# A change to a kernel

A Trainium2 kernel in raw Bass. Each change is traced through the code before it is run; then its result is given, and at the end why.

## The inputs

From the reference program:

~~~python
kernel_name = 'mk_flamingo_gated_d4_seqx_r8_dc3a0c'
~~~

The reference program's inputs, by name, type and shape:

~~~text
x: float32 [8, 128, 128]
ctx_1024: float32 [8, 128, 128]
_lenS2: int32 [8]
mask_BxSxS2_bf0: bool [8, 128, 128]
mask_BxSxS2_ik0: int32 [8, 128, 128]
g_xattn: float32 [4]
g_ffn: float32 [4]
L0_xattn_Wq: float32 [16, 64, 128]
L0_xattn_Wk: float32 [16, 64, 128]
L0_xattn_Wv: float32 [16, 64, 128]
L0_xattn_Wo: float32 [128, 1024]
L0_ffn_w_gate: float32 [512, 128]
L0_ffn_w_up: float32 [512, 128]
L0_ffn_w_down: float32 [128, 512]
L1_xattn_w_q: float32 [128, 128]
L1_xattn_w_k: float32 [128, 128]
L1_xattn_w_v: float32 [128, 128]
L1_xattn_w_o: float32 [128, 128]
L1_xattn_b_o: float32 [128]
L1_ffn_Wg: float32 [128, 8]
L1_ffn_W1: float32 [8, 128, 512]
L1_ffn_b1: float32 [8, 512]
L1_ffn_W2: float32 [8, 512, 128]
L1_ffn_b2: float32 [8, 128]
L2_xattn_W: float32 [128, 128]
L2_xattn_b: float32 [128]
L2_ffn_W_fc: float32 [512, 128]
L2_ffn_ln_w: float32 [512]
L2_ffn_ln_b: float32 [512]
L2_ffn_W_proj: float32 [128, 512]
L3_xattn_w_q: float32 [128, 128]
L3_xattn_b_q: float32 [128]
L3_xattn_w_k: float32 [128, 128]
L3_xattn_b_k: float32 [128]
L3_xattn_w_v: float32 [128, 128]
L3_xattn_b_v: float32 [128]
L3_xattn_w_o: float32 [128, 128]
L3_xattn_b_o: float32 [128]
L3_ffn_norm1_w: float32 [128]
L3_ffn_w1: float32 [512, 128]
L3_ffn_act_scale: float32 [1]
L3_ffn_act_bias: float32 [1]
L3_ffn_norm2_w: float32 [512]
L3_ffn_w2: float32 [128, 512]
~~~

## The kernel

This version passes the check below. Parts that the changes do not touch are left out, as marked.

~~~python
from contextlib import ExitStack
import concourse.bass as bass
from concourse import mybir
F32 = mybir.dt.float32
BF16 = mybir.dt.bfloat16
I32 = mybir.dt.int32
U8 = mybir.dt.uint8
U32 = mybir.dt.uint32
ALU = mybir.AluOpType
ACT = mybir.ActivationFunctionType
AX = mybir.AxisListType
P = 128
B = 8
N = B * P
H = 16
DK0 = 64
DK = P // H
GH = 4
G = H // GH
VW = DK + 1
VW0 = DK0 + 1
F = 512
FT = F // P
NE = 8
# ... lines 25 to 32 left out
LN_EPS = 1e-5
STATS = 6
# ... lines 35 to 44 left out
TERNARY = ["gateT", "upT", "downT", "fcT", "projT", "w1T", "w2T"]
class Item:
    def __init__(self, b, rep):
        self.b, self.rep, self.k = b, rep, rep % 2
    def back(self, n):
        return Item(self.b - n, self.rep - n) if self.rep - n >= 0 else None
class Event:
    def __init__(self, sem, per, base):
        self.sem, self.per, self.base = sem, per, base
    def at(self, item, j=None):
        return self.per * item.b + (self.base + (self.per if j is None else j))
def steps_of(offsets):
    last = max(at + B + LAG[n] for n, at in offsets.items())
    return [("steps", [(n, t - at) for n, at in offsets.items() if 0 <= t - at < B + LAG[n]]) for t in range(last)]
# ... lines 59 to 66 left out
def walk(eng, plan, stages, before={}, after={}, run=lambda layer, fn, it, *args: fn(it, *args)):
# ... lines 68 to 75 left out
    def slot(layer, s, entries, loop=None):
# ... lines 77 to 82 left out
    def single(layer, s, loop=None):
# ... lines 84 to 86 left out
    for what in plan:
        if what[0] == "steps":
            for at in what[1]:
                before.get(at, lambda: None)()
            for n in range(SLOTS):
                for _ in turns(*[slot(layer, s, stages[layer][n]) for layer, s in what[1] if layer in stages]):
                    pass
            for at in what[1]:
                after.get(at, lambda: None)()
        elif what[1] in stages:
            _, layer, first, passes = what
            if eng is None:
                for s in range(first, first + 2 * passes):
                    single(layer, s)
            else:
                with eng.Fori(0, passes) as i:
                    for s in range(first, first + 2):
                        single(layer, s, i)
# ... lines 105 to 116 stand in the diff
            return ctx.enter_context(nc.sbuf_tensor(name, shape, dt))
        def sem(name):
            return ctx.enter_context(nc.semaphore(name))
        shared = {}
        def events(layer, **per):
            out = {}
            for name, n in per.items():
                key = f"{KIND[layer]}_{name}"
# ... lines 125 to 128 left out
        col = {}
        packed = []
        for n, pack in enumerate(PACKS):
            tile = sb(f"pack{n}", [P, sum(pack.values())])
            packed.append(tile)
            at = 0
# ... lines 135 to 138 left out
        ctxT = col["ctxT"].rearrange("p (b t) -> p b t", b=B)
        ctx_tok = col["ctx"].rearrange("p (b d) -> p b d", b=B)
        ident = col["ident"]
# ... lines 142 to 156 left out
        va_1 = sb("va_1", [P, B, H, VW])
        va_3 = sb("va_3", [P, B, H, VW])
        stats = [sb(f"stats{n}", [P, 2, STATS]) for n in range(2)]
        mv = [sb(f"mv{n}", [P, 2, 2]) for n in range(2)]
        stats_h = sb("stats_h", [P, 2, STATS])
        mv_h = sb("mv_h", [P, 2, 2])
# ... lines 163 to 172 stand in the diff
        rden = sb("rden", [P, 2, H])
        o_n = sb("o_n", [P, 2, H * DK0])
        oT = sb("oT", [P, 2, H * DK0])
        minus_half = sb("minus_half", [P, 1])[:, 0:1]
        minus_magic = sb("minus_magic", [P, 1])[:, 0:1]
        xm = sb("xm", [P, 2, P])
# ... lines 179 to 181 left out
        hid = sb("hid", [P, 2, F])
        hid2 = sb("hid2", [P, 2, F])
        sg = sb("sg", [P, 2, F])
        hqT = sb("hqT", [P, 2, F], BF16)
        tern = {n: sb(f"t_{n}", [P, F], F32 if n in ("fcT", "projT") else BF16) for n in TERNARY}
# ... lines 187 to 190 left out
        projw = sb("projw", [P, F])
# ... lines 192 to 211 left out
        bank = [ctx.enter_context(nc.psum_tensor(f"bank{i}", [P, 512], F32)) for i in range(8)]
        S_BANK, T_BANK, O_BANK, R_BANK = (0, 1), (2, 3), (4, 5), (6, 7)
# ... lines 214 to 237 left out
        att = dict(ln=3, rs=2, xt=1, xt_sb=1, scores=G, shifted=2 * G, probs=G, probsT=G, probsT_sb=G, pv=G, y=1, resid=1)
        ffn = dict(ln=3, rs=2, xt=1, xt_sb=1, ht=1, ht_sb=1, y=1, resid=1)
        E = {
# ... lines 241 to 264 left out
        for a in (A0, A1, A3):
            for g in range(G):
                emptied[a, f"s{g}"] = ("shifted", 2 * g + 2)
                emptied[a, f"t{g}"] = ("probsT_sb", g + 1)
                emptied[a, f"pv{g}"] = ("norm", 2 * g + 2 if a == A0 else 2)
        for a in (A1, A3):
            emptied[a, "xt"] = ("xt_sb", 1)
            emptied[a, "q"] = ("q_sb", G)
            emptied[a, "ot"] = ("ot_sb", 1)
            emptied[a, "y"] = ("resid", 1)
        for t in range(FT):
            emptied[MOE, f"h{t}"] = ("gelu", t + 1)
        def wait(eng, layer, name, item, j=None):
# ... lines 278 to 283 stand in the diff
        block = ctx.enter_context(nc.Block())
        @block.sync
        def _(sp):
            cut = sum(PACK_FIRST.values()) - N
            sp.dma_start(packed[0][:, 0:cut], packs[0][:, 0:cut]).then_inc(loaded[0], 16)
            sp.dma_start(packed[0][:, cut:], packs[0][:, cut:]).then_inc(loaded[5], 16)
# ... lines 290 to 309 left out
            wait(sp, A0, "y", Item(B - 1, B - 1))
# ... lines 311 to 317 left out
            for e in range(NE):
                wait(sp, MOE, "y_sb", Item(e, e))
                sp.dma_start(yrows[e, 0:SLOT, :].rearrange("(p c) d -> p (c d)", c=SC), y_out[0:SP_, e % 2, :]
                             ).then_inc(y_stored[e % 2], 16)
                if e + EXPERT_BUFS < NE:
                    wait(sp, MOE, "y", Item(e, e))
                    load_expert(e + EXPERT_BUFS)
            wait(sp, F3, "resid", Item(B - 1, B - 1))
            sp.dma_start(out_d, col["x"]).then_inc(stored, 16)
            sp.wait_ge(stored, 16)
        @block.gpsimd
        def _(pool):
            pool.memset(minus_half, -0.5).then_inc(pool_const, 1)
            for k in range(2):
                pool.memset(kz[:, k, :], 0.0).then_inc(cleared, 1)
                pool.memset(va0[:, k, :, DK0:VW0], 1.0).then_inc(cleared, 1)
# ... lines 334 to 338 left out
            pool.tensor_copy(identb[:, :], ident).then_inc(pool_const, 1)
            pool.tensor_copy(onesb[:, :], ones).then_inc(pool_const, 1)
            def masks():
                pool.wait_ge(loaded[2], 16)
                pool.tensor_copy(utrib[:, :], col["utri"]).then_inc(pool_const, 1)
                pool.wait_ge(mask1_loaded, 16)
                pool.tensor_scalar(neg1[:, :, :], mask1_i32[:, :, :], 0.0, NEG, ALU.is_equal, ALU.mult).then_inc(pool_const, 1)
# ... lines 346 to 348 left out
                pool.tensor_scalar(qneg[:, :], lens_f[:, :], col["piota"], NEG, ALU.is_le, ALU.mult).then_inc(pool_const, 1)
                pool.wait_ge(pool_const, 7)
                for b in range(B):
                    pool.tensor_scalar(neg2[:, b, :], col["kiota"], lens_f[:, b:b + 1], qneg[:, b:b + 1], ALU.is_ge,
                                       ALU.mult).then_inc(pool_const, 1)
            def inverse_root(it, layer, name, out, src, scale, eps):
                ev = E[layer][name]
                pool.tensor_scalar(out, src, scale, eps, ALU.mult, ALU.add).then_inc(ev.sem, 1)
                pool.wait_ge(ev.sem, ev.at(it, 1))
                pool.tensor_tensor(out, out, minus_half, ALU.pow).then_inc(ev.sem, 1)
            def rs(it, layer):
                wait(pool, layer, "ln", it, 2)
# ... lines 361 to 367 stand in the diff
            def weigh(it):
                wait(pool, F3, "biased", it)
                wait(pool, F3, "ht", it.back(2))
                pool.tensor_tensor(hid2[:, it.k, :], hid[:, it.k, :], col["nw2"], ALU.mult).then_inc(E[F3]["hw"].sem, 1)
            def mask_keys(it, layer, kT):
                if it.rep == 0:
                    pool.wait_ge(kv_act, 2 if layer == A1 else 6)
                    if layer == A1:
                        pool.wait_ge(rows_zeroed, 48)
                    else:
                        wait(pool, MOE, "y", Item(NE - 1, NE - 1))
                n = K4_BUFS[layer]
                wait(pool, layer, "scores", it.back(n))
                pool.tensor_tensor(k4[layer][:, it.b % n, :].rearrange("p (h t) -> p h t", h=GH),
                                   kT[:, bass.ds(it.b, 1), :].to_broadcast([P, GH, P]),
                                   col["hmask"].rearrange("p (h a) -> p h a", a=1).to_broadcast([P, GH, P]),
                                   ALU.mult).then_inc(E[layer]["k4"].sem, 1)
            def scatter(it):
                wait(pool, ROUTE, "row", it)
# ... lines 387 to 391 left out
            def fetch(b):
                for j in range(TOPK):
                    pool.indirect_dma_start(y_got[:, b, j, :], None, yrows_d,
                                            bass.IndirectOffsetOnAxis(ap=row_of[:, b, j:j + 1], axis=0)
# ... lines 396 to 401 left out
            def fetch_ahead(it):
                if it.rep + 2 < B:
                    fetch(it.rep + 2)
            stages = {
                A0: [[(0, rs, A0)], [], [], []],
                F0: [[(0, rs, F0)], [], [], []],
# ... lines 408 to 414 stand in the diff
            walk(pool, PLAN, stages, before={(A2, 0): first_fetches}, after={(A0, 1): masks})
        @block.scalar
        def _(act):
            def evac(dst, src, layer, name, **kw):
                act.activation(dst, src, ACT.Identity if kw else ACT.Copy, **kw).then_inc(E[layer][name].sem, 1)
            def xt_sb(it, layer):
                wait(act, layer, "xt", it)
                evac(xnT[SIDE[layer]][:, it.k, :], bank[R_BANK[0]][:, 0:P], layer, "xt_sb")
            def exps(it, layer, g):
                wait(act, layer, "shifted", it, 2 * g + 2)
                act.activation(prob[:, g % 2, :], prob[:, g % 2, :], ACT.Exp,
                               scale=float(DK0 if layer == A0 else DK) ** -0.5).then_inc(E[layer]["probs"].sem, 1)
            def probsT_sb(it, layer, g):
                wait(act, layer, "probsT", it, g + 1)
                evac(probT[:, g % 2, :], bank[T_BANK[g % 2]][:, :], layer, "probsT_sb")
            def k_sb(it, c):
                wait(act, A0, "kps", it, c + 1)
                kv = kz[:, it.k, :].rearrange("p (t a n) -> p t a n", t=8, a=2)
                src = bank[R_BANK[0]][:, :].rearrange("p (t n) -> p t n", t=4)
                for a in range(2):
                    evac(kv[64 * a:64 * a + 64, 4 * c:4 * c + 4, a, :], src[64 * a:64 * a + 64], A0, "k_sb")
            def q_sb0(it, c):
                wait(act, A0, "qps", it, c + 1)
                evac(qT[:, it.k, 512 * c:512 * c + 512], bank[R_BANK[1]][:, :], A0, "q_sb")
            def q_sb(it, layer):
                wait(act, layer, "q", it)
                for g in range(G):
                    mine = slice(GH * DK * g, GH * DK * g + GH * DK)
                    kw = dict(bias=col["bq_3"][mine]) if layer == A3 else {}
# ... lines 444 to 458 stand in the diff
            def hq_sb(it, layer):
                wait(act, layer, "ht", it)
                evac(hqT[:, it.k, :], bank[bank_of_ht[layer]][:, :], layer, "ht_sb", bias=minus_magic)
            def half_gate(it):
                wait(act, F0, "gate", it)
                wait(act, F0, "quant", it)
                wait(act, F0, "hid", it.back(2))
                act.activation(sg[:, it.k, :], bank[T_BANK[0]][:, :], ACT.Tanh, scale=qs[:, it.k, 3:4]
                               ).then_inc(E[F0]["tanh"].sem, 1)
                evac(hid[:, it.k, :], bank[T_BANK[0]][:, :], F0, "gate_sb", scale=qs[:, it.k, 3:4])
            def up_sb(it):
                wait(act, F0, "up", it)
                wait(act, F0, "ht", it.back(2))
                evac(hid2[:, it.k, :], bank[bank_of_up[F0]][:, :], F0, "up_sb", scale=qs[:, it.k, 4:5])
            def relu3(it):
                k = it.k
                wait(act, F3, "up", it)
                wait(act, F3, "quant", it)
                act.activation(sg[:, k, :], bank[bank_of_up[F3]][:, :], ACT.Relu, scale=qs[:, k, 3:4]
# ... lines 478 to 480 left out
            def hid3(it):
                k = it.k
                wait(act, F3, "hw", it.back(2))
                wait(act, F3, "squared", it)
                act.activation(hid[:, k, :], sg[:, k, :], ACT.Identity, bias=col["act_sb"][:, 1:2],
                               scale=col["act_sb"][:, 0:1]).then_inc(E[F3]["biased"].sem, 1)
                wait(act, F3, "rh", it.back(2))
                wait(act, F3, "biased", it)
                act.activation(sg[:, k, :], hid[:, k, :], ACT.Square, accum_out=hs[:, k, 0:1]
# ... lines 490 to 499 stand in the diff
                    wait(act, MOE, "h", it, t + 1)
                    act.activation(hT[:, it.k, t, :], bank[t][:, 0:SLOT], ACT.Gelu_apprx_tanh,
                                   bias=expert[it.b % EXPERT_BUFS][:, F + t:F + t + 1]).then_inc(E[MOE]["gelu"].sem, 1)
            def kv_sb(n, c):
                kT, va = ((kT_1, va_1), (kT_3, va_3))[n]
                kw = dict(bias=col["bk_3"]) if n else {}
                half = slice(4 * (c % 2), 4 * (c % 2) + 4)
# ... lines 507 to 510 left out
                else:
                    act.activation(va[:, half, :, 0:DK], bank[c][:, :].rearrange("p (b h n) -> p b h n", b=4, h=H),
# ... lines 513 to 516 left out
            def prepare():
                act.wait_ge(loaded[0], 16)
                act.activation(tanh_g[:, :], col["gates"], ACT.Tanh).then_inc(gates_ready, 1)
                for c in range(4):
                    kv_sb(0, c)
            def route_exp():
                act.wait_ge(route_dve, 1)
                act.activation(w_tok[:, :, :], w_tok[:, :, :], ACT.Exp).then_inc(route_act, 1)
            def attention(layer):
                return [
                    [(2, exps, layer, 3), (2, probsT_sb, layer, 2)],
                    [(3, ot_sb, layer), (1, exps, layer, 0), (2, probsT_sb, layer, 3)],
                    [(1, exps, layer, 1), (1, probsT_sb, layer, 0), (0, xt_sb, layer)],
                    [(1, exps, layer, 2), (1, probsT_sb, layer, 1), (0, q_sb, layer)]]
            stages = {
                A0: [[(2, exps, A0, 3), (2, probsT_sb, A0, 2), (0, k_sb, 0), (0, kv3_sb, 0)],
                     [(1, exps, A0, 0), (2, probsT_sb, A0, 3), (0, k_sb, 1), (0, kv3_sb, 1)],
                     [(0, xt_sb, A0), (1, exps, A0, 1), (1, probsT_sb, A0, 0), (0, q_sb0, 0), (0, kv3_sb, 2)],
                     [(1, exps, A0, 2), (1, probsT_sb, A0, 1), (0, q_sb0, 1), (0, kv3_sb, 3)]],
                F0: [[(1, up_sb)], [], [None, None, (0, xq_sb, F0), (1, hq_sb, F0)], [None, (0, half_gate)]],
# ... lines 537 to 544 stand in the diff
            act.wait_ge(prep_dve, 1)
            act.wait_ge(cleared, 7)
            prepare()
            walk(act, PLAN, stages, before={(MOE, 0): route_exp})
        @block.tensor
        def _(pe):
            def before_in_bank(layer, piece, b):
                mine = bank_of(layer, piece, b)
                here = order.index((layer, piece, b))
                return next((p for p in reversed(order[:here]) if bank_of(*p) == mine), None)
            def claim(it, layer, piece):
                found = before_in_bank(layer, piece, it.rep)
# ... lines 557 to 560 left out
                if pl != layer:
                    wait(pe, pl, name, Item(pb, pb), j)
# ... lines 563 to 567 left out
                    assert pl == layer and E[layer][name].at(Item(pb, pb), j) > 0
                wait(pe, layer, name, Item(it.b + (pb - it.rep), pb), j)
            def bank_of(layer, piece, b):
                k = b % 2
                if layer == MOE:
                    return int(piece[1]) if piece[0] == "h" else {"xt": R_BANK[0], "y": O_BANK[k]}[piece]
                if layer in (A0, A1, A3):
                    if piece[0] == "s":
                        return S_BANK[int(piece[1]) % 2]
                    if piece[0] == "t":
                        return T_BANK[int(piece[1]) % 2]
                    if piece.startswith("pv"):
                        return O_BANK[int(piece[2]) % 2 if layer == A0 else k]
# ... lines 581 to 587 stand in the diff
                        "y": bank_of_y[layer]}[piece]
            def xt(it, layer):
                wait(pe, layer, "ln" if layer not in (F0, F3) else "quant", it)
                claim(it, layer, "xt")
                src = xn_all[:, it.b, :] if layer == ROUTE else (xm if layer in (F0, F3) else xn[SIDE[layer]])[:, it.k, :]
                pe.transpose(bank[R_BANK[0]][:, 0:P], src, ident).then_inc(E[layer]["xt"].sem, 1)
            def scores(it, layer, g):
                claim(it, layer, f"s{g}")
                out = bank[S_BANK[g % 2]]
                neg = {A0: neg0, A1: neg1, A3: None}[layer]
# ... lines 598 to 617 left out
            def probsT(it, layer, g):
                wait(pe, layer, "probs", it, g + 1)
# ... lines 620 to 622 left out
                mm_.then_inc(E[layer]["probsT"].sem, 1)
            def pv(it, layer, g):
                wait(pe, layer, "probsT_sb", it, g + 1)
# ... lines 626 to 639 left out
                mm_.then_inc(E[layer]["pv"].sem, 1)
            def proj0(it, which, c):
                piece = f"{which}{c}"
                if which == "q" and c == 0:
                    wait(pe, A0, "xt_sb", it)
# ... lines 645 to 655 left out
            def ot0(it, c):
                wait(pe, A0, "norm", it, 4 * c + 4)
                piece = f"ot{c}"
# ... lines 659 to 662 left out
                mm_.then_inc(E[A0]["ot"].sem, 1)
            def y0(it):
                wait(pe, A0, "ot_sb", it)
                claim(it, A0, "y")
                out = bank[R_BANK[1]][:, 0:P]
                for t in range(8):
                    mm_ = pe.matmul(out, oT[:, it.k, P * t:P * t + P], col["woT_0"][:, P * t:P * t + P],
                                    start=(t == 0), stop=(t == 7))
                mm_.then_inc(E[A0]["y"].sem, 1)
            def q(it, layer):
                wait(pe, layer, "xt_sb", it)
                claim(it, layer, "q")
                pe.matmul(bank[R_BANK[1]][:, 0:P], col["wqT_1" if layer == A1 else "wqT_3"], xnT[0][:, it.k, :],
                          start=True, stop=True).then_inc(E[layer]["q"].sem, 1)
# ... lines 677 to 707 stand in the diff
                claim(it, layer, piece)
# ... lines 709 to 715 stand in the diff
                    wait(pe, layer, "hid", it)
                claim(it, layer, "ht")
                for t in range(FT):
                    mm_ = pe.transpose(bank[bank_of_ht[layer]][:, P * t:P * t + P], src[:, it.k, P * t:P * t + P], ident)
                mm_.then_inc(E[layer]["ht"].sem, 1)
            def y_ffn(it, layer, w):
                wait(pe, layer, "ht_sb", it)
                claim(it, layer, "y")
# ... lines 724 to 730 stand in the diff
                mm_.then_inc(E[layer]["y"].sem, 1)
            def logits(it):
                wait(pe, ROUTE, "xt_sb", it)
                claim(it, ROUTE, "lg")
                pe.matmul(bank[T_BANK[1]][:, 0:NE], xnT[1][:, it.k, :], col["wg"], start=True, stop=True
                          ).then_inc(E[ROUTE]["logits"].sem, 1)
            def xt_e(it):
                pe.wait_ge(x_loaded[it.b], 16)
                claim(it, MOE, "xt")
                for c in range(SC):
                    mm_ = pe.transpose(bank[R_BANK[0]][:, SP_ * c:SP_ * c + SP_], x_in[0:SP_, it.b, P * c:P * c + P],
                                       ident[0:SP_, 0:SP_])
                mm_.then_inc(E[MOE]["xt"].sem, 1)
            def hidden(it, piece):
                t = int(piece[1])
                claim(it, MOE, piece)
                if t == 0:
                    pe.wait_ge(expert_loaded[it.b], 16)
                    wait(pe, MOE, "xt_sb", it)
                pe.matmul(bank[t][:, 0:SLOT], expert[it.b % EXPERT_BUFS][:, P * t:P * t + P], xeT[:, it.k, :],
                          start=True, stop=True).then_inc(E[MOE]["h"].sem, 1)
            def down(it):
                claim(it, MOE, "y")
                wait(pe, MOE, "gelu", it)
# ... lines 755 to 787 left out
            def weight_sums():
                pe.wait_ge(wsum_dve, len(TERNARY))
                wait(pe, A0, "v_sb", Item(2, 2))
                pe.matmul(bank[R_BANK[0]][:, 0:len(TERNARY)], ones, asum[:, :], start=True, stop=True).then_inc(wsum_pe, 1)
                pe.wait_ge(wsum_dve, len(TERNARY) + 1)
            def places(it):
                claim(it, ROUTE, "places")
                wait(pe, ROUTE, "lg", it)
                wait(pe, ROUTE, "before", it)
                out = bank[R_BANK[0]][:, 0:NE]
                pe.matmul(out, utrib[:, :], chosen[:, it.b, :], start=True, stop=False)
                pe.matmul(out, onesb[:, :], before_b[:, it.b, :], start=False, stop=True).then_inc(E[ROUTE]["places"].sem, 1)
            def fold():
                pe.wait_ge(tern_dve, 3 * len(TERNARY))
                wait(pe, ROUTE, "row", Item(B - 1, B - 1))
# ... lines 803 to 806 left out
            def attention(layer):
                return [
                    [(1, scores, layer, 0), (2, probsT, layer, 2), (2, pv, layer, 1), (3, ot, layer)],
                    [(1, scores, layer, 1), (2, probsT, layer, 3), (2, pv, layer, 2), (3, y, layer)],
                    [(1, scores, layer, 2), (1, probsT, layer, 0), (2, pv, layer, 3), (0, xt, layer)],
                    [(1, scores, layer, 3), (1, probsT, layer, 1), (0, q, layer), (1, pv, layer, 0)]]
            stages = {
                A0: [[(1, scores, A0, 0), (2, probsT, A0, 2), (3, ot0, 1), (2, pv, A0, 1), (0, proj0, "k", 0), (0, kv3, 0)],
                     [(1, scores, A0, 1), (2, probsT, A0, 3), (0, proj0, "k", 1), (3, y0), (2, pv, A0, 2), (0, xt, A0),
                      (2, ot0, 0), (0, kv3, 1)],
                     [(1, scores, A0, 2), (1, probsT, A0, 0), (0, proj0, "v", 0), (0, proj0, "q", 0), (2, pv, A0, 3), (0, kv3, 2)],
                     [(1, scores, A0, 3), (1, probsT, A0, 1), (0, proj0, "v", 1), (0, proj0, "q", 1), (1, pv, A0, 0), (0, kv3, 3)]],
                F0: [[(2, y_ffn, F0, tern["downT"]), (1, up, F0, "up", tern["upT"][:, :], xqT)], [],
                     [None, None, (0, xt, F0), (1, ht, F0)],
                     [None, (0, up, F0, "gate", tern["gateT"][:, :], xqT)]],
                A1: attention(A1),
# ... lines 823 to 830 stand in the diff
            }
            def piece_name(layer, fn, args):
                if fn is xt:
                    return "xt"
                if fn in (scores, probsT, pv):
                    return {scores: "s", probsT: "t", pv: "pv"}[fn] + str(args[1])
                if fn is proj0:
                    return args[0] + str(args[1])
                if fn is ot0:
                    return f"ot{args[0]}"
                if fn is up:
# ... lines 842 to 854 left out
            walk(pe, PLAN, stages,
                 before={(A0, 3): weight_sums, (F0, 0): ternary_ready(3), (A0, 1): banks_free, (A2, 0): fold,
                         (F2, 0): lambda: pe.wait_ge(fold_dve, FT + 1)})
        @block.vector
        def _(dve):
            def chain(layer, name, it, start=0):
                ev = E[layer][name]
                count = [start]
                def do(ins, hold=True):
                    ins.then_inc(ev.sem, 1)
                    count[0] += 1
                    yield
                    if hold:
                        dve.wait_ge(ev.sem, ev.at(it, count[0]))
# ... lines 869 to 875 stand in the diff
                    if it.rep == 0:
                        dve.wait_ge(loaded[5], 16)
                elif layer == A2:
                    wait(dve, A2, "sum", it)
                else:
                    wait(dve, BEFORE[layer], "resid", it)
                do = chain(layer, "ln", it)
                z = SIDE[layer]
                yield from do(dve.bn_stats(stats[z][:, it.k, :], xs(it)))
                yield from do(dve.bn_aggr(mv[z][:, it.k, :], stats[z][:, it.k, :]), hold=False)
            def ln(it, layer):
                k = it.k
                wait(dve, layer, "rs", it)
                if it.rep >= 2:
                    wait(dve, layer, "xt", it.back(2))
                elif layer in PREVIOUS:
                    last = Item(B - 2 + k, B - 2 + k)
                    wait(dve, PREVIOUS[layer], "xt", last)
# ... lines 894 to 896 left out
                yield from do(dve.tensor_scalar(out, xs(it), mv[z][:, k, 0:1], rstd[z][:, k, 0:1], ALU.subtract, ALU.mult),
                   hold=layer in (F0, F3))
            def resid(it, layer):
                n = {A0: 0, A1: 1, A2: 2, A3: 3, F2: 6}[layer]
                wait(dve, layer, "y", it)
                out = bank[bank_of_y.get(layer, R_BANK[1])][:, 0:P].rearrange("p (a n) -> p a n", a=1)
                dve.scalar_tensor_tensor(xs(it), out, tanh_g[:, n:n + 1], xs(it), ALU.mult, ALU.add
                                         ).then_inc(E[layer]["resid"].sem, 1)
            def resid_q(it, layer):
                wait(dve, layer, "y", it)
                scale = hs[:, it.k, 7:8]
                out = bank[bank_of_y[layer]][:, 0:P].rearrange("p (a n) -> p a n", a=1)
                dve.scalar_tensor_tensor(xs(it), out, scale, xs(it), ALU.mult, ALU.add).then_inc(E[layer]["resid"].sem, 1)
            def shifted(it, layer, g):
                src = bank[S_BANK[g % 2]][:, :].rearrange("p (h t) -> p h t", h=GH)
                m = mx[:, g % 2, :]
                wait(dve, layer, "scores", it, g + 1)
                do = chain(layer, "shifted", it, 2 * g)
# ... lines 915 to 922 stand in the diff
            def v_sb(it, c):
                wait(dve, A0, "vps", it, c + 1)
                wait(dve, A0, "pv", it.back(2), 2 * c + 2)
                dve.tensor_copy(va0[:, it.k, 8 * c:8 * c + 8, 0:DK0], bank[R_BANK[0]][:, :].rearrange(
                    "p (h n) -> p h n", h=8)).then_inc(E[A0]["v_sb"].sem, 1)
            def ot_sb0(it, c):
                wait(dve, A0, "ot", it, c + 1)
                if c == 0:
                    wait(dve, A0, "y", it.back(2))
                dve.tensor_copy(oT[:, it.k, 512 * c:512 * c + 512], bank[R_BANK[1]][:, :]).then_inc(E[A0]["ot_sb"].sem, 1)
            def norm0(it, g):
                src = bank[O_BANK[g % 2]][:, 0:GH * VW0].rearrange("p (h n) -> p h n", h=GH)
                wait(dve, A0, "pv", it, g + 1)
# ... lines 936 to 938 left out
                if g == 0:
                    wait(dve, A0, "ot", it.back(2))
                yield from do(dve.tensor_tensor(o_n[:, it.k, 256 * g:256 * g + 256].rearrange("p (h n) -> p h n", h=GH),
                                     src[:, :, 0:DK0], r.to_broadcast([P, GH, DK0]), ALU.mult), hold=False)
            def norm(it, layer):
                src = bank[O_BANK[it.k]][:, 0:H * VW].rearrange("p (h n) -> p h n", h=H)
                wait(dve, layer, "pv", it)
                do = chain(layer, "norm", it)
                r = rden[:, it.k, :].rearrange("p (h a) -> p h a", a=1)
                yield from do(dve.reciprocal(r, src[:, :, DK:VW]))
                wait(dve, layer, "ot", it.back(2))
                yield from do(dve.tensor_tensor(o_n[:, it.k, 0:P].rearrange("p (h n) -> p h n", h=H), src[:, :, 0:DK],
                                     r.to_broadcast([P, H, DK]), ALU.mult), hold=False)
            def shift2(it):
# ... lines 953 to 967 stand in the diff
                if it.rep == 0:
                    dve.wait_ge(wsum_dve, RED_DONE)
                do = chain(F0, "quant", it)
                wait(dve, F0, "up_sb", it.back(2))
                yield from do(dve.tensor_reduce(qs[:, k, 0:1], xn[1][:, k, :], AX.X, ALU.max, apply_absolute_value=True))
                yield from do(dve.tensor_scalar(qs[:, k, 1:2], qs[:, k, 0:1], 1e-5, 1.0 / 127.0, ALU.max, ALU.mult))
                yield from do(dve.reciprocal(qs[:, k, 2:3], qs[:, k, 1:2]))
                yield from do(dve.tensor_scalar(qs[:, k, 3:5], wmean[:, 0:2], qs[:, k, 1:2], None, ALU.mult))
                wait(dve, F0, "xt", it.back(2))
                yield from do(dve.tensor_scalar(xm[:, k, :], xn[1][:, k, :], qs[:, k, 2:3], MAGIC, ALU.mult, ALU.add))
            def hid0(it):
                k = it.k
                wait(dve, F0, "up_sb", it)
# ... lines 981 to 994 left out
            def quant3(it):
                k = it.k
                do = chain(F3, "quant", it)
                wait(dve, F3, "xt", it.back(2))
# ... lines 999 to 1007 left out
            def ln_quant(it, layer):
                yield from ln(it, layer)
                yield from (quant0 if layer == F0 else quant3)(it)
            def hq3(it):
                k = it.k
                do = chain(F3, "hq", it)
                wait(dve, F3, "hw", it)
                yield from do(dve.tensor_reduce(hs[:, k, 1:2], hid2[:, k, :], AX.X, ALU.max, apply_absolute_value=True))
                wait(dve, F3, "rh", it)
                yield from rms_quant(do, hs[:, k, :], wmean[:, 6:7], hid2[:, k, :])
                yield from do(dve.tensor_scalar(hs[:, k, 7:8], hs[:, k, 3:4], tanh_g[:, 7:8], None, ALU.mult))
            def hid2_stats(it):
# ... lines 1020 to 1032 stand in the diff
                wait(dve, ROUTE, "logits", it)
                do = chain(ROUTE, "lg", it)
                src = bank[T_BANK[1]][:, 0:NE]
                yield from do(dve.max(top[:, b, :], src))
                yield from do(dve.max_index(topi[:, b, :], top[:, b, :], src))
                eiota = col["eiota"].rearrange("p (k e) -> p k e", k=1).to_broadcast([P, TOPK, NE])
                yield from do(dve.tensor_tensor(oh[:, b, :, :], eiota, topi[:, b, 0:TOPK].rearrange("p (k a) -> p k a", a=1
                                                ).to_broadcast([P, TOPK, NE]), ALU.is_equal))
                yield from do(dve.tensor_tensor(chosen[:, b, :], oh[:, b, 0, :], oh[:, b, 1, :], ALU.add))
                if b == 0:
                    dve.tensor_scalar(before_b[:, 0, :], col["eiota"], float(REGION // P), None, ALU.mult
                                      ).then_inc(E[ROUTE]["before"].sem, 1)
                if b + 1 < B:
                    wait(dve, ROUTE, "before", it)
                    dve.tensor_tensor(before_b[:, b + 1, :], before_b[:, b, :], chosen[:, b, :], ALU.add
                                      ).then_inc(E[ROUTE]["before"].sem, 1)
            def row_numbers(it):
                wait(dve, ROUTE, "places", it)
# ... lines 1051 to 1065 left out
            def xeT_sb(it):
                wait(dve, MOE, "xt", it)
                wait(dve, MOE, "h", it.back(2))
                dve.tensor_copy(xeT[:, it.k, :], bank[R_BANK[0]][:, 0:SLOT]).then_inc(E[MOE]["xt_sb"].sem, 1)
# ... lines 1070 to 1088 left out
            def sum_stats(it):
# ... lines 1090 to 1094 left out
                def do(self, ins, hold=True):
                    ins.then_inc(self.s, 1)
                    self.n += 1
                    if hold:
                        dve.wait_ge(self.s, self.n)
            rt = Count(route_dve)
            sums, ternary = Count(wsum_dve), Count(tern_dve)
            def weights(it):
                for n in {1: range(0, 4), 2: range(4, 7)}.get(it.rep, ()):
                    dve.wait_ge(loaded[3], 16)
                    sums.do(dve.tensor_reduce(asum[:, n:n + 1], col[TERNARY[n]], AX.X, ALU.add, apply_absolute_value=True),
                            hold=False)
# ... lines 1107 to 1135 left out
            def prepare():
# ... lines 1137 to 1140 left out
                dve.scalar_tensor_tensor(neg0[:, :, :], mask0_u8[:, :, :], NEG,
                                         col["causal"].rearrange("p (a t) -> p a t", a=1).to_broadcast([P, B, P]),
                                         ALU.mult, ALU.min).then_inc(prep_dve, 1)
                dve.wait_ge(cleared, 7)
                dve.wait_ge(gates_ready, 1)
            def attention(layer):
                return [
                    [[(1, shifted, layer, 0), (0, ln_stats, layer)]],
                    [[(1, shifted, layer, 1), (0, ln, layer)], (3, resid, layer)],
                    [(1, shifted, layer, 2)],
                    [[(1, shifted, layer, 3), (2, norm, layer)]]]
            stages = {
                A0: [[[(1, shifted, A0, 0), (0, ln_stats, A0)], (2, norm0, 1), (3, ot_sb0, 1)],
                     [[(1, shifted, A0, 1), (0, ln, A0), (0, weights)], (3, resid, A0), (2, norm0, 2), (2, ot_sb0, 0)],
                     [(1, shifted, A0, 2), (0, v_sb, 0), (2, norm0, 3)],
                     [(1, shifted, A0, 3), (0, v_sb, 1), (1, norm0, 0)]],
                F0: [[(2, resid_q, F0), (0, ln_stats, F0)], [[(1, hid0), (0, ln_quant, F0)]], [], []],
# ... lines 1158 to 1165 stand in the diff
            prepare()
            walk(dve, PLAN, stages, before={(A0, 3): means, (MOE, 0): weigh_experts, (A2, 0): fold})
def pack(arrays, pack_):
    import numpy as np
    return np.ascontiguousarray(np.concatenate([arrays[n].reshape(P, w) for n, w in pack_.items()], axis=1))
def kernel(**inputs):
# ... lines 1172 to 1187 left out
    cols = dict(
        ctxT=a["ctx_1024"].transpose(2, 0, 1), ctx=a["ctx_1024"].transpose(1, 0, 2), x=a["x"].transpose(1, 0, 2),
        wkT_1=a["L1_xattn_w_k"].T, wkT_3=a["L3_xattn_w_k"].T,
        wvT_13=np.concatenate([a["L1_xattn_w_v"].T, a["L3_xattn_w_v"].T], axis=1),
        ident=np.eye(P, dtype=f), ones=np.ones((P, P), f),
# ... lines 1193 to 1206 left out
        fcT=a["L2_ffn_W_fc"].T, projT=tiles(a["L2_ffn_W_proj"].T), w1T=a["L3_ffn_w1"].T, w2T=tiles(a["L3_ffn_w2"].T),
# ... lines 1208 to 1227 left out
~~~

## The check

Each version is built for the chip and then run in the instruction-level simulator with its race detector on. The run must end, and the outputs must be finite and agree with the reference within bounds. A version can fail by a data race, a semaphore race, a deadlock, NaN or inf, wrong values, a read of memory that it has not written, or a refusal by the build. The simulator fills memory that was never written with NaN and refuses most reads of bytes that still belong to an earlier tile.

## Change 1, to the kernel above

~~~diff
--- before.py
+++ after.py
@@ -105,12 +105,12 @@
 RED_DONE = len(TERNARY) + 6
 EXPERT_BUFS = 5
 A0, F0, A1, ROUTE, MOE, A2, F2, A3, F3 = range(9)
-LAG = [3, 2, 3, 1, 2, 3, 2, 3, 2]
+LAG = [3, 2, 3, 1, 2, 1, 1, 3, 2]
 KIND = ["att", "ffn", "att", "route", "moe", "att", "ffn", "att", "ffn"]
-SIDE = [0, 1, 0, 1, None, 0, 1, 0, 1]
+SIDE = [0, 1, 0, 1, None, 2, 3, 0, 1]
 PLAN = (steps_of({F0: 4, A0: 0, A1: 8, ROUTE: 12})
         + [("steps", [(MOE, s)]) for s in range(NE + 2)]
-        + steps_of({A2: 0, F2: 4, A3: 8, F3: 12}))
+        + steps_of({A2: 0, F2: 2, A3: 4, F3: 8}))
 def build(nc, packs, rows_d, mask0_d, mask1_d, lens_d, experts_d, xrows_d, yrows_d, out_d):
     with ExitStack() as ctx:
         def sb(name, shape, dt=F32):
@@ -163,10 +163,30 @@
         rstd = [sb(f"rstd{n}", [P, 2, 4]) for n in range(2)]
         xn = [sb(f"xn{n}", [P, 2, P]) for n in range(2)]
         xnT = [sb(f"xnT{n}", [P, 2, P]) for n in range(2)]
-        qT = sb("qT", [P, 2, H * DK0])
         kz = sb("kz", [P, 2, 2 * H * DK0])
         qz = sb("qz", [P, 2, F])
+        qT = sb("qT", [P, 2, H * DK0])
         va0 = sb("va0", [P, 2, H, VW0])
+        late = va0[:, :, :, :].rearrange("p k h n -> p (k h n)")
+        at = 0
+        def spare(*shape):
+            nonlocal at
+            n = 2
+            for w in shape:
+                n *= w
+            view = late[:, at:at + n]
+            at += n
+            if len(shape) == 1:
+                return view.rearrange("p (k n) -> p k n", k=2)
+            return view.rearrange("p (k a n) -> p k a n", k=2, a=shape[0])
+        for _ in (A2, F2):
+            xn.append(spare(P))
+            xnT.append(spare(P))
+            stats.append(spare(STATS))
+            mv.append(spare(2))
+            rstd.append(spare(4))
+        prob2, probT2, mx2, rden2 = spare(P), spare(P), spare(2), spare(2)
+        hid_f2, hT_f2 = qT[:, :, 0:F], qT[:, :, F:2 * F]
         prob = sb("prob", [P, 2, F])
         probT = sb("probT", [P, 2, F])
         mx = sb("mx", [P, 2, GH])
@@ -278,6 +298,8 @@
             if item is not None:
                 ev = E[layer][name]
                 eng.wait_ge(ev.sem, ev.at(item, j))
+        def mine_of(layer):
+            return slice(P, 2 * P) if layer == A2 else slice(0, P)
         bank_of_up = {F0: T_BANK[1], F2: T_BANK[1], F3: T_BANK[1]}
         bank_of_ht = {F0: T_BANK[1], F2: T_BANK[0], F3: T_BANK[0]}
         bank_of_y = {F0: R_BANK[0], F2: R_BANK[1], F3: R_BANK[1]}
@@ -361,7 +383,7 @@
                 inverse_root(it, layer, "rs", rstd[SIDE[layer]][:, it.k, 0:1], mv[SIDE[layer]][:, it.k, 1:2], 1.0, LN_EPS)
             def rs_hid(it):
                 wait(pool, F2, "hid", it, 2)
-                inverse_root(it, F2, "rs_hid", rstd[1][:, it.k, 1:2], mv_h[:, it.k, 1:2], 1.0, LN_EPS)
+                inverse_root(it, F2, "rs_hid", rstd[SIDE[F2]][:, it.k, 1:2], mv_h[:, it.k, 1:2], 1.0, LN_EPS)
             def rms(it, src, j, v, n, name):
                 wait(pool, F3, src, it, j)
                 inverse_root(it, F3, name, v[:, it.k, 4:5], v[:, it.k, 0:1], 1.0 / n, 1e-8)
@@ -408,7 +430,7 @@
                 A1: [[(0, rs, A1)], [(0, mask_keys, A1, kT_1)], [], []],
                 ROUTE: [[(0, rs, ROUTE)], [], [], [(1, scatter)]],
                 A2: [[(0, rs, A2)], [(0, fetch_ahead)], [], []],
-                F2: [[(0, rs, F2)], [], [(1, rs_hid)], []],
+                F2: [[(0, rs, F2)], [], [], [(0, rs_hid)]],
                 A3: [[(0, rs, A3)], [(0, mask_keys, A3, kT_3)], [], []],
                 F3: [[(0, rs, F3)], [(0, rms, "quant", 1, qs, P, "rq")], [(1, weigh), (1, rms, "sumsq", 1, hs, F, "rh")], []],
             }
@@ -444,15 +466,15 @@
                     evac(qz[mine, it.k, P * g:P * g + P], bank[R_BANK[1]][mine, 0:P], layer, "q_sb", **kw)
             def ot_sb(it, layer):
                 wait(act, layer, "ot", it)
-                evac(oT[:, it.k, 0:P], bank[R_BANK[0]][:, 0:P], layer, "ot_sb")
+                evac(oT[:, it.k, mine_of(layer)], bank[R_BANK[0]][:, 0:P], layer, "ot_sb")
             def exps2(it):
                 wait(act, A2, "scores", it)
                 wait(act, A2, "shift", it)
-                act.activation(prob[:, it.k, 0:P], bank[S_BANK[it.k]][:, 0:P], ACT.Exp, bias=mx[:, it.k, 1:2],
-                               scale=float(P) ** -0.5, accum_out=rden[:, it.k, 1:2]).then_inc(E[A2]["probs"].sem, 1)
+                act.activation(prob2[:, it.k, :], bank[S_BANK[1]][:, 0:P], ACT.Exp, bias=mx2[:, it.k, 1:2],
+                               scale=float(P) ** -0.5, accum_out=rden2[:, it.k, 1:2]).then_inc(E[A2]["probs"].sem, 1)
             def probsT_sb2(it):
                 wait(act, A2, "probsT", it)
-                evac(probT[:, it.k, 0:P], bank[O_BANK[1 - it.k]][:, 0:P], A2, "probsT_sb")
+                evac(probT2[:, it.k, :], bank[O_BANK[it.k]][:, 0:P], A2, "probsT_sb")
             def xq_sb(it, layer):
                 wait(act, layer, "xt", it)
                 evac(xqT[:, it.k, :], bank[R_BANK[0]][:, 0:P], layer, "xt_sb", bias=minus_magic)
@@ -490,10 +512,10 @@
                                ).then_inc(E[F3]["sumsq"].sem, 1)
             def gelu2(it):
                 wait(act, F2, "up", it)
-                act.activation(hid[:, it.k, :], bank[bank_of_up[F2]][:, :], ACT.Gelu).then_inc(E[F2]["gelu"].sem, 1)
+                act.activation(hid_f2[:, it.k, :], bank[bank_of_up[F2]][:, :], ACT.Gelu).then_inc(E[F2]["gelu"].sem, 1)
             def hT_sb2(it):
                 wait(act, F2, "ht", it)
-                evac(hid2[:, it.k, :], bank[bank_of_ht[F2]][:, :], F2, "ht_sb")
+                evac(hT_f2[:, it.k, :], bank[bank_of_ht[F2]][:, :], F2, "ht_sb")
             def gelu_e(it):
                 wait(act, MOE, "y", it.back(2))
                 for t in range(FT):
@@ -537,8 +559,8 @@
                 A1: attention(A1),
                 ROUTE: [[], [], [(0, xt_sb, ROUTE)], []],
                 MOE: [[(1, gelu_e)], [], [], []],
-                A2: [[(1, xt_sb, A2), (2, exps2)], [], [(3, ot_sb, A2), (2, probsT_sb2)], []],
-                F2: [[], [(1, gelu2), (2, hT_sb2)], [], [(0, xt_sb, F2)]],
+                A2: [[(1, probsT_sb2)], [None, (1, ot_sb, A2), (0, xt_sb, A2)], [], [(0, exps2)]],
+                F2: [[(1, hT_sb2)], [None, None, None, (0, xt_sb, F2)], [None, None, (0, gelu2)], []],
                 A3: attention(A3),
                 F3: [[(1, relu3)], [(1, hid3), None, (2, hq_sb, F3)], [], [None, None, (0, xq_sb, F3)]],
             }
@@ -581,7 +603,7 @@
                     return R_BANK[{"xt": 0, "k0": 0, "k1": 0, "q0": 1, "q1": 1, "v0": 0, "v1": 0, "ot0": 1, "ot1": 1,
                                    "y": 1, "q": 1, "ot": 0}[piece]]
                 if layer == A2:
-                    return {"xt": 6, "ot": 6, "y": 7, "s": S_BANK[k], "t": O_BANK[1 - k], "pv": O_BANK[k]}[piece]
+                    return {"xt": 6, "ot": 6, "y": 7, "s": S_BANK[1], "t": O_BANK[k], "pv": O_BANK[k]}[piece]
                 if layer == ROUTE:
                     return {"xt": R_BANK[0], "lg": T_BANK[1], "places": R_BANK[0]}[piece]
                 return {"xt": R_BANK[0], "gate": T_BANK[0], "up": bank_of_up[layer], "ht": bank_of_ht[layer],
@@ -677,31 +699,31 @@
             def ot(it, layer):
                 wait(pe, layer, "norm", it)
                 claim(it, layer, "ot")
-                pe.transpose(bank[R_BANK[0]][:, 0:P], o_n[:, it.k, 0:P], ident).then_inc(E[layer]["ot"].sem, 1)
+                pe.transpose(bank[R_BANK[0]][:, 0:P], o_n[:, it.k, mine_of(layer)], ident).then_inc(E[layer]["ot"].sem, 1)
             def y(it, layer):
                 n = {A1: 1, A2: 2, A3: 3}[layer]
                 claim(it, layer, "y")
                 out = bank[R_BANK[1]][:, 0:P]
                 pe.matmul(out, ones, col[f"bo_{n}"], start=True, stop=False)
                 wait(pe, layer, "ot_sb", it)
-                pe.matmul(out, oT[:, it.k, 0:P], col[f"woT_{n}"], start=False, stop=True).then_inc(E[layer]["y"].sem, 1)
+                pe.matmul(out, oT[:, it.k, mine_of(layer)], col[f"woT_{n}"], start=False, stop=True).then_inc(E[layer]["y"].sem, 1)
             def scores2(it):
                 wait(pe, A2, "xt_sb", it)
                 claim(it, A2, "s")
                 if it.rep == 0:
                     pe.wait_ge(pool_const, 7 + B)
-                out = bank[S_BANK[it.k]][:, 0:P].rearrange("p (a n) -> p a n", a=1)
+                out = bank[S_BANK[1]][:, 0:P].rearrange("p (a n) -> p a n", a=1)
                 pe.matmul(out, identb[:, :], neg2[:, bass.ds(it.b, 1), :], start=True, stop=False)
-                pe.matmul(out, xnT[0][:, it.k, :], ctxT[:, bass.ds(it.b, 1), :], start=False, stop=True
+                pe.matmul(out, xnT[SIDE[A2]][:, it.k, :], ctxT[:, bass.ds(it.b, 1), :], start=False, stop=True
                           ).then_inc(E[A2]["scores"].sem, 1)
             def probsT2(it):
                 wait(pe, A2, "probs", it)
                 claim(it, A2, "t")
-                pe.transpose(bank[O_BANK[1 - it.k]][:, 0:P], prob[:, it.k, 0:P], ident).then_inc(E[A2]["probsT"].sem, 1)
+                pe.transpose(bank[O_BANK[it.k]][:, 0:P], prob2[:, it.k, :], ident).then_inc(E[A2]["probsT"].sem, 1)
             def pv2(it):
                 wait(pe, A2, "probsT_sb", it)
                 claim(it, A2, "pv")
-                pe.matmul(bank[O_BANK[it.k]][:, 0:P].rearrange("p (a n) -> p a n", a=1), probT[:, it.k, 0:P],
+                pe.matmul(bank[O_BANK[it.k]][:, 0:P].rearrange("p (a n) -> p a n", a=1), probT2[:, it.k, :],
                           ctx_tok[:, bass.ds(it.b, 1), :], start=True, stop=True).then_inc(E[A2]["pv"].sem, 1)
             def up(it, layer, piece, w, lhs):
                 wait(pe, layer, "xt_sb", it)
@@ -709,7 +731,7 @@
                 pe.matmul(bank[bank_of(layer, piece, it.rep)][:, :], lhs[:, it.k, :], w, start=True, stop=True
                           ).then_inc(E[layer][piece].sem, 1)
             def ht(it, layer):
-                src = hid2 if layer != F2 else hid
+                src = hid2 if layer != F2 else hid_f2
                 if layer == F3:
                     wait(pe, layer, "hq", it)
                 else:
@@ -724,7 +746,7 @@
                 out = bank[bank_of(layer, "y", it.rep)][:, 0:P]
                 if layer == F2:
                     pe.matmul(out, ones, crow[:, :], start=True, stop=False)
-                src = hid2 if layer == F2 else hqT
+                src = hT_f2 if layer == F2 else hqT
                 for t in range(FT):
                     mm_ = pe.matmul(out, src[:, it.k, P * t:P * t + P], w[:, P * t:P * t + P],
                                     start=(t == 0 and layer != F2), stop=(t == FT - 1))
@@ -823,8 +845,8 @@
                 ROUTE: [[(1, logits)], [None, None, None, None, (1, places)], [(0, xt, ROUTE)], []],
                 MOE: [[(0, xt_e), (1, hidden, "h0"), (1, hidden, "h1"), (1, hidden, "h2"), (1, hidden, "h3"), (2, down)],
                       [], [], []],
-                A2: [[(1, xt, A2)], [(3, ot, A2), (2, probsT2)], [(1, scores2)], [(2, pv2), (3, y, A2)]],
-                F2: [[(1, up, F2, "up", tern["fcT"][:, :], xnT[1])], [(2, ht, F2)], [None, None, (2, y_ffn, F2, projw)], [(0, xt, F2)]],
+                A2: [[None, (1, pv2)], [None, (1, ot, A2), (0, xt, A2)], [(0, scores2)], [(1, y, A2), None, None, (0, probsT2)]],
+                F2: [[(1, ht, F2)], [None, None, None, (0, xt, F2)], [(1, y_ffn, F2, projw), (0, up, F2, "up", tern["fcT"][:, :], xnT[SIDE[F2]])], []],
                 A3: attention(A3),
                 F3: [[(1, up, F3, "up", tern["w1T"][:, :], xqT)], [None, None, (2, ht, F3)], [None, None, (2, y_ffn, F3, tern["w2T"])],
                      [None, None, (0, xt, F3)]],
@@ -869,7 +891,7 @@
                 return do
             def xs(it):
                 return x_sb[:, bass.ds(it.b, 1), :]
-            PREVIOUS = {A1: A0, ROUTE: F0, A2: A1, F2: ROUTE, A3: A2, F3: F2}
+            PREVIOUS = {A1: A0, ROUTE: F0, A3: A1, F3: ROUTE}
             BEFORE = {F0: A0, A1: F0, ROUTE: A1, A2: ROUTE, F2: A2, A3: F2, F3: A3}
             def ln_stats(it, layer):
                 if layer == A0:
@@ -915,8 +937,6 @@
                 yield from do(dve.tensor_reduce(m, src, AX.X, ALU.max))
                 if g >= 2 or it.rep >= 1:
                     wait(dve, layer, "probsT", it, g - 1)
-                elif layer == A3:
-                    wait(dve, A2, "probsT", Item(B - 2 + g, B - 2 + g))
                 yield from do(dve.tensor_tensor(prob[:, g % 2, :].rearrange("p (h t) -> p h t", h=GH), src,
                                      m.rearrange("p (h a) -> p h a", a=1).to_broadcast([P, GH, P]), ALU.subtract),
                    hold=False)
@@ -953,15 +973,15 @@
                 wait(dve, A2, "scores", it)
                 wait(dve, A2, "probs", it.back(2))
                 do = chain(A2, "shift", it)
-                yield from do(dve.tensor_reduce(mx[:, it.k, 0:1], bank[S_BANK[it.k]][:, 0:P], AX.X, ALU.max))
-                yield from do(dve.tensor_scalar(mx[:, it.k, 1:2], mx[:, it.k, 0:1], -float(P) ** -0.5, None, ALU.mult), hold=False)
+                yield from do(dve.tensor_reduce(mx2[:, it.k, 0:1], bank[S_BANK[1]][:, 0:P], AX.X, ALU.max))
+                yield from do(dve.tensor_scalar(mx2[:, it.k, 1:2], mx2[:, it.k, 0:1], -float(P) ** -0.5, None, ALU.mult), hold=False)
             def norm2(it):
                 wait(dve, A2, "pv", it)
                 wait(dve, A2, "probs", it)
                 do = chain(A2, "norm", it)
-                yield from do(dve.reciprocal(rden[:, it.k, 0:1], rden[:, it.k, 1:2]))
+                yield from do(dve.reciprocal(rden2[:, it.k, 0:1], rden2[:, it.k, 1:2]))
                 wait(dve, A2, "ot", it.back(2))
-                yield from do(dve.tensor_scalar(o_n[:, it.k, 0:P], bank[O_BANK[it.k]][:, 0:P], rden[:, it.k, 0:1], None, ALU.mult),
+                yield from do(dve.tensor_scalar(o_n[:, it.k, P:2 * P], bank[O_BANK[it.k]][:, 0:P], rden2[:, it.k, 0:1], None, ALU.mult),
                    hold=False)
             def quant0(it):
                 k = it.k
@@ -1020,13 +1040,13 @@
                 k = it.k
                 wait(dve, F2, "gelu", it)
                 do = chain(F2, "hid", it)
-                yield from do(dve.bn_stats(stats_h[:, k, :], hid[:, k, :]))
+                yield from do(dve.bn_stats(stats_h[:, k, :], hid_f2[:, k, :]))
                 yield from do(dve.bn_aggr(mv_h[:, k, :], stats_h[:, k, :]), hold=False)
             def hid2_ln(it):
                 k = it.k
                 do = chain(F2, "hid", it, 2)
                 wait(dve, F2, "rs_hid", it)
-                yield from do(dve.tensor_scalar(hid[:, k, :], hid[:, k, :], mv_h[:, k, 0:1], rstd[1][:, k, 1:2], ALU.subtract, ALU.mult),
+                yield from do(dve.tensor_scalar(hid_f2[:, k, :], hid_f2[:, k, :], mv_h[:, k, 0:1], rstd[SIDE[F2]][:, k, 1:2], ALU.subtract, ALU.mult),
                    hold=False)
             def choose(it):
                 b = it.b
@@ -1158,8 +1178,8 @@
                 A1: attention(A1),
                 ROUTE: [[(0, ln_stats, ROUTE), (1, choose)], [(0, ln, ROUTE), (1, row_numbers)], [], []],
                 MOE: [[(0, xeT_sb), (2, y_sb)], [], [], []],
-                A2: [[[(3, norm2), (0, sum_stats)]], [(0, ln, A2)], [], [(1, shift2), (3, resid, A2)]],
-                F2: [[(0, ln_stats, F2)], [(0, ln, F2)], [[(1, hid2_stats), (2, resid, F2)]], [(1, hid2_ln)]],
+                A2: [[(0, sum_stats)], [(1, norm2), (0, ln, A2)], [(0, shift2)], [(1, resid, A2)]],
+                F2: [[(1, hid2_ln), (0, ln_stats, F2)], [(0, ln, F2)], [(1, resid, F2)], [(0, hid2_stats)]],
                 A3: attention(A3),
                 F3: [[(0, ln_stats, F3)], [(0, ln_quant, F3)], [(0, scale3), (2, resid_q, F3)], [(1, hq3)]],
             }
~~~

### Trace

1. Hunks in order.
   - `LAG`, `SIDE` and the offsets change: A2 and F2 get lag 1 and sides 2 and 3, and the late plan is {A2: 0, F2: 2, A3: 4, F3: 8}. The `KIND` line is unchanged.
   - `qT` moves. `spare` carves xn, xnT, stats, mv, rstd, prob2, probT2, mx2 and rden2 out of `va0`. `hid_f2` and `hT_f2` are views of `qT`.
   - `mine_of` gives A2 columns P:2P of o_n and oT.
   - `rs_hid` uses `rstd[SIDE[F2]]` and moves to slot 3, lag 0.
   - ACT functions are retargeted: exps2 reads bank 1, probsT_sb2 reads `O_BANK[it.k]`. The ACT stages are rearranged.
   - `bank_of` for A2 gives s = bank 1 and t = pv = `O_BANK[k]`. The PE functions and stages follow.
   - `PREVIOUS` loses A2 and F2, with A3 now after A1 and F3 after ROUTE. `shifted` loses its A3 wait on A2.
   - DVE shift2, norm2, the hid functions and the stages follow.

2. Spare size. One layer takes 256+256+12+4+8 = 536 elements, two take 1072. prob2, probT2, mx2 and rden2 take 256+256+4+4 = 520. The sum is 1592, and `va0` holds 2·16·65 = 2080 per partition. All views fit, are fp32 and start on partition 0. `qT` holds 1024 per k, exactly two F-wide views. No new storage is taken.

3. Could A0's last readers of `va0` and `qT` still run? `norm0` waits on "pv" for every item on DVE, and A2's first write into `va0` comes later on DVE. `gelu2` waits on F2 "up", and matmuls complete in program order per the Trainium skill's TensorE page, so A0's scores are finished. Uses of these tensors in left-out lines cannot be judged.

4. Does `shifted` for A3 need the removed wait? A2 no longer touches `prob`. The last reader is A1's probsT, and A3's `shifted` first waits on A3 "scores", a later PE instruction. That closes it. `PREVIOUS` for A3 and F3 now names the real last users of xn[0] and xn[1].

5. Are the two-deep A2 buffers safe? PE issues scores2(b) in step b slot 2, after probsT2(b-2). Then exps2(b), which waits on "scores", overwrites prob2 safely. norm2(b-2) precedes shift2(b) on DVE, so rden2 is consumed. For F2, ht(b-2) precedes up(b) on PE, so gelu2(b) may overwrite hid_f2. These close.

6. O banks. A2 item b holds bank 4+b%2 from step b slot 3 to norm2(b) at step b+1 slot 1. A3 item c holds 4+c%2 from step c+5 slot 3 to step c+6 slot 3. At step 6 slot 3, probsT2(6) claims bank 4 from A3 item 0, released by norm(0) in the same slot, whose pv inputs were issued earlier. pv0 of A3 item 1 uses bank 5, released by norm2(5). The banks themselves allow progress.

7. Data order between layers by step. A2 resid(b) is at step b+1 slot 3 and F2 ln_stats(b) at b+2 slot 0. F2 resid(b) is at b+3 slot 2 and A3 ln_stats(b) at b+4 slot 0. A3 resid(b) is at b+7 and F3 ln_stats(b) at b+8. The data flow is consistent.

8. Semaphore counts. `Event.at` returns `per * item.b + (base + ...)`, and the event key is `f"{KIND[layer]}_{name}"`, looked up beside `shared = {}`. A2 and A3 both have KIND "att", F2 and F3 both "ffn". Is the "ln" semaphore of A2 then the one of A3? The printed key holds no layer number, and `base` exists only to place one layer's counts after another's. The four lines that fill `shared` are left out, so this rests on the key, on `shared` and on `base`.

9. Old plan under this reading. A2 wrote "ln" in steps 0..7 and A3 from step 8, exactly B steps later. A0 at 0 with A1 at 8, and F2 at 4 with F3 at 12, keep the same distance. With ln=3 per item, each attention layer takes 24 counts, so bases are A0 0, A1 24, A2 48, A3 72. At old step 8 the value was 72 when A3 item 0 first incremented, and its wait for 73 was met.

10. New plan, first trips. Step 0: A2 item 0 takes "ln" from 48 to 51. Steps 1 to 3 take it to 60. F2 starts at step 2 with "ffn_ln" after F0 and meets no overlap. Both run normally.

11. New plan, step 4 slot 0 on DVE. A2 `sum_stats` for item 4 contributes at most two increments, reaching 62. F2 works on its own semaphore. A3 `ln_stats` for item 0 issues `bn_stats(...)` through `do`, adding one: at most 63. With `hold=True` it then executes `dve.wait_ge(ev.sem, ev.at(it, count[0]))` with at = 3·0 + 72 + 1 = 73.

12. Can another engine supply the missing ten? Every printed "ln" increment comes from `chain(layer, "ln", ...)`, which is DVE code. The remaining ones, A2 ln(4) and items 5 to 7, stand behind this wait in the same stream. The Trainium skill's PSUM page states that VectorE's queue is strict FIFO, so none can overtake. DVE stops at 63 or less against 73.

13. Could an earlier wait be met by the wrong increment? Pool's `rs` for A2 item 4 waits for 62, and A3's increment at step 4 may supply it in place of A2's `bn_aggr`. Both incrementers sit on the one DVE queue, so the count sequence is fixed; this is a weaker and later worry than the stop. F3 at 8 against F2 at 2 repeats the overlap for "ffn_ln" at steps 8 and 9, but is not reached.

14. The other engines drain. PE waits for A2 "ln" of item 4 before xt(4), ACT for that transpose, and SP for F3 "resid". Nothing clears or raises the semaphore.

15. Weighing. Buffers, banks and layer order close. The shortened A2-to-A3 distance of 4 steps, against B = 8, breaks the ordered counts of a shared semaphore on every schedule. The forecast is a stop on DVE at step 4, with a semaphore race report as the lesser possibility, and a pass only if the left-out lines give each layer its own semaphore.

Verdict before the run: it deadlocks (chance of passing: 15 in 100).

### Result

The version deadlocked.

~~~text
DeadlockException: Deadlock detected!
simulate(): machine quiescent with 18 timeline(s) still parked — deadlock:
  core 0 I-106: parked on SemWait { wait: SyncWait { sync_type: semaphore, id: 182, ant_name: Some("ffn_resid"), wait_mode: sem_ge_imm, wait_value: Some(24), wait_reg: None }, receive_overhead_ns: 0 }
  core 0 I-1315: parked on SemWait { wait: SyncWait { sync_type: semaphore, id: 173, ant_name: Some("att_ot"), wait_mode: sem_ge_imm, wait_value: Some(28), wait_reg: None }, receive_overhead_ns: 8 }
  core 0 I-3969: parked on SemWait { wait: SyncWait { sync_type: semaphore, id: 172, ant_name: Some("att_norm"), wait_mode: sem_ge_imm, wait_value: Some(88), wait_reg: None }, receive_overhead_ns: 12 }
  core 0 I-407: parked on SemWait { wait: SyncWait { sync_type: semaphore, id: 154, ant_name: Some("att_ln"), wait_mode: sem_ge_imm, wait_value: Some(62), wait_reg: None }, receive_overhead_ns: 35 }
[cut]
~~~

## Trying a fix

Steps 8 to 12 found it: `KIND` joins A2 with A3. `att_ln` 62 is Pool's `rs` for A2 item 4; `att_norm` 88 and `att_ot` 28 belong to A2 item 3; `ffn_resid` 24 is SP's. DVE's 73 is cut. F2 and F3 share likewise.

~~~diff
--- before.py
+++ after.py
@@ -107,5 +107,5 @@
 A0, F0, A1, ROUTE, MOE, A2, F2, A3, F3 = range(9)
 LAG = [3, 2, 3, 1, 2, 1, 1, 3, 2]
-KIND = ["att", "ffn", "att", "route", "moe", "att", "ffn", "att", "ffn"]
+KIND = ["att", "ffn", "att", "route", "moe", "route", "moe", "att", "ffn"]
 SIDE = [0, 1, 0, 1, None, 2, 3, 0, 1]
 PLAN = (steps_of({F0: 4, A0: 0, A1: 8, ROUTE: 12})
~~~

A2 now counts after ROUTE and F2 after MOE, both finished in the plan before, while A3 follows A1 and F3 follows F0. No overlapping layers then share a name. Reusing two kinds limits the new semaphores, but their total and the bases rest on left-out lines. A bank claim or race in the closer A2, F2 and A3 schedule may have been hidden by the stop. Chance of passing: 72 in 100.

The patched version passed the check.

The run confirms that separate counts for A2 and F2 end the deadlock; it was not run on a chip. The patch cures the fault and gives up no overlap. That ROUTE and MOE place their counts first was a guess at left-out lines, which the pass bears out. The forecast's "No overlapping layers then share a name" is false: A0 and A1 still share `att`, eight steps apart. The F2 half was not tested alone. That DVE stands at the wait for 73 is inferred from the code, since the printed part of the message does not show that wait.

## Why change 1 failed

A wait for a count on a shared semaphore presumes that the earlier layer's increments can all come first. When they stand behind that wait on the same in-order queue, it cannot end. The old offsets kept A3 eight steps behind A2, the number of items. The rule comes from the code's counts plus the PSUM page's strict FIFO for VectorE. A chip would hang too, since the counts and the queue are the same there.

The trace in hindsight. Steps 8 to 12 decided it.

Step 14 is false in "PE waits for A2 "ln" of item 4 before xt(4), ACT for that transpose". In slot 1 `(1, ot, A2)` precedes `(0, xt, A2)`, so TensorE parks in `ot` of item 3, and ScalarE in `ot_sb` of item 3.

The message leaves `att_ln` below 62, within step 11's bound of 63, and so answers step 13: A3's increment did not meet Pool's wait. With at most 61 reached, at least twelve increments were missing for 73, not step 12's ten. Step 4 is false in calling ROUTE the real last user of `xn[1]`, as far as the printed code shows: for ROUTE, `xt` reads `xn_all`, and the printed reads of `xn[1]` before F3 are F0's in `quant0`. ROUTE does use `xnT[1]`. This played no part in the deadlock.

In the patched version F3 and F2 still overlap in time, but they no longer share the `ffn_ln` count that step 13 names. Step 8 rested on left-out lines of `events`; the `att_` names and values confirm it.

To carry over. When a schedule change lets two layers overlap, check whether they share a counting semaphore whose bases assume that all of the earlier layer's increments of it come before the later layer's. The layers themselves may overlap, as A0 and A1 do, if each shared count keeps that order. Compare the new step distance with the number of items, and look for missing increments that stand behind the wait on the same in-order queue, or behind other waits that depend on it.
